# A change to a kernel

A Trainium2 kernel in raw Bass. Each change is traced through the code before it is run; then its result is given, and at the end why.

## The inputs

From the reference program:

~~~python
kernel_name = 'mk_macaron_d2_jaxref_r8_3252b5'
~~~

The reference program's inputs, by name, type and shape:

~~~text
L0_attn_x: float32 [16, 256, 128]
L0_attn_w_qkv: float32 [384, 128]
L0_attn_w_gated: float32 [128, 128]
L0_attn_w_proj: float32 [128, 128]
L0_attn_gn_weight: float32 [128]
L0_attn_gn_bias: float32 [128]
L0_ffn_rW1: float32 [128, 512]
L0_ffn_rb1: float32 [512]
L0_ffn_rW2: float32 [512, 512]
L0_ffn_rb2: float32 [512]
L0_ffn_rW3: float32 [512, 8]
L0_ffn_rb3: float32 [8]
L0_ffn_eW1: float32 [8, 128, 512]
L0_ffn_eb1: float32 [8, 512]
L0_ffn_eW2: float32 [8, 512, 128]
L0_ffn_eb2: float32 [8, 128]
L1_attn_w_qkv: float32 [384, 128]
L1_attn_w_proj: float32 [128, 128]
L1_attn_b_proj: float32 [128]
L1_ffn_wq: float32 [128, 128]
L1_ffn_wk: float32 [128, 128]
L1_ffn_wv: float32 [128, 128]
L1_ffn_wp: float32 [128, 128]
L1_ffn_wo: float32 [128, 128]
L1_ffn_ln1_g: float32 [128]
L1_ffn_ln1_b: float32 [128]
L1_ffn_ln2_g: float32 [128]
L1_ffn_ln2_b: float32 [128]
L1_ffn_sel_w: float32 [128, 32]
L1_ffn_keys: float32 [32, 128, 128]
L1_ffn_values: float32 [32, 128, 128]
~~~

## The kernel

This version passes the check below. Parts that the changes do not touch are left out, as marked.

~~~python
from contextlib import ExitStack
import numpy as np
import concourse.bass as bass
from concourse import mybir
F32 = mybir.dt.float32
F32R = mybir.dt.float32r
BF16 = mybir.dt.bfloat16
U32 = mybir.dt.uint32
ALU = mybir.AluOpType
ACT = mybir.ActivationFunctionType
AX = mybir.AxisListType
P = 128
B, T, C = 16, 256, 128
TT = T // P
# ... lines 15 to 17 left out
KH = HID // P
# ... lines 19 to 21 left out
ROWS = 96
KROWS = ROWS + 3 * H // 2
# ... lines 24 to 50 left out
def is_first(s, at=0):
    return isinstance(s, int) and s == at
def within(s, first, last):
    return not isinstance(s, int) or first <= s <= last
def before(item, n=1):
# ... lines 56 to 58 left out
def routed_ffn(nc, tag, x_sb, k, w):
    G, GT, NB = B // 2, 4, 4
    S = E0 * CAP
    SW, NW = 2 * CAP, E0 // 2
    XW = NB * CAP
    W = GT * P
    HR, KR = 4, 3
    x_g = x_sb[:, :, :].rearrange("p (g t) c -> p g t c", t=GT)
    with ExitStack() as ctx:
# ... lines 68 to 73 left out
        h1 = a.sb("h1", [P, KH, W])
        h1_hi, h1_lo = a.sb("h1_hi", [P, KH, W], F32R), a.sb("h1_lo", [P, KH, W], F32R)
        h2 = a.sb("h2", [P, KH, W])
# ... lines 77 to 84 left out
        hh = w.shared[:, 0:HR * KH * XW].rearrange("p (e j s) -> p e j s", e=HR, j=KH)
        eot = a.sb("eot", [P, NB, E0, CAP])
        eos, own = a.sb("eos", [ROWS, NB, NW, C]), a.sb("gts", [ROWS, GT, NW, P])
        stack = [k.qs[0:ROWS, n, :, :].rearrange("p h t -> p (h t)").bitcast(F32) for n in range(2)]
        gts = [stack[0].rearrange("p (t v c) -> p t v c", t=GT, v=NW), own, stack[1].rearrange("p (t v c) -> p t v c", t=GT, v=NW)]
        orders = {"ra": [], "rv": [], "ea": [], "ev": []}
        for s in range(G + 3):
# ... lines 92 to 110 left out
            for ring, half in (("ea", 0), ("ev", 1)):
                into = orders[ring]
                if closed:
                    into += [("eos", (q - 1, half)), ("eos", (q - 1, 2 + half))]
# ... lines 115 to 132 left out
        (ln_stats, ln_aggr, ln_veps, ln_rstd, xn_ready, top_ready, lg_ready, ex_ready, den_step, sc_ready, best_step,
         mask_step, off_ready, d_ready, g_ready, padded, xt_ready, h1_ready, zeroed, ks_zeroed) = [a.sem(n) for n in (
             "ln_stats ln_aggr ln_veps ln_rstd xn_ready top_ready lg_ready ex_ready den_step sc_ready best_step "
             "mask_step off_ready d_ready g_ready padded xt_ready h1_ready zeroed ks_zeroed").split()]
# ... lines 137 to 147 left out
        def _(pe):
            def turn_x(g):
                ra.free(pe, "x", g)
                pe.wait_ge(xn_ready, (g + 1) * GT)
# ... lines 152 to 154 left out
            def split_product(out, pairs):
                for j, ((w_hi, w_lo), (v_hi, v_lo)) in enumerate(pairs):
# ... lines 157 to 177 left out
            def layer2(g, m):
                ROUTE[m].free(pe, "h2", (g, m))
                chunk = slice(m * P, (m + 1) * P)
                if m == 0:
# ... lines 182 to 184 left out
                    for j in range(KH):
# ... lines 186 to 188 left out
                    for j in range(KH):
                        pe.wait_ge(h1_ready, g * KH + j + 1)
                        mm = nc.tensor.matmul(out, w.rw2_hi[:, j, chunk], h1_lo[:, j, :], start=False, stop=(j == KH - 1))
                    mm.then_inc(ROUTE[0].filled, 1)
                    return
                split_product(ROUTE[m].bank("h2", (g, m)), [((w.rw2_hi[:, j, chunk], w.rw2_lo[:, j, chunk]),
                                                             (h1_hi[:, j, :], h1_lo[:, j, :])) for j in range(KH)])\
                    .then_inc(ROUTE[m].filled, 1)
            def partial(g):
# ... lines 198 to 200 left out
                for m in range(KH):
                    ROUTE[m].done(pe, "h2", (g, m))
                for j in range(KH):
# ... lines 204 to 242 left out
            def output(q, e):
# ... lines 244 to 248 left out
                for j in range(KH):
                    mm = nc.tensor.matmul(home.bank("out", pair)[:, e % 2 * XW:(e % 2 + 1) * XW], w.ew2[:, e, j, :],
                                          hh[:, e % HR, j, :], start=(j == 0), stop=(j == KH - 1))
# ... lines 252 to 261 left out
            def turn_slots(q):
                ea.done(pe, "out", (q, 2))
                ev.done(pe, "out", (q, 3))
                for b in range(NB):
                    EXPERT[b % 2].free(pe, "eos", (q, b))
                    for v in range(NW):
                        mm = nc.tensor.transpose(EXPERT[b % 2].bank("eos", (q, b))[0:SW, v * P:(v + 1) * P],
                                                 eot[:, b, 2 * v:2 * v + 2, :], k.ident)
                    mm.then_inc(EXPERT[b % 2].filled, 1)
            def back(q, half):
                g = 2 * q + half
                ev.free(pe, "back", (q, half))
                for b in range(2):
                    EXPERT[b].done(pe, "eos", (q, 2 * half + b))
                ea.done(pe, "weights", (g, 2))
                ev.done(pe, "weights", (g, 3))
                for t in range(GT):
                    for v in range(NW):
                        mm = nc.tensor.matmul(ev.bank("back", (q, half))[:, t * P:(t + 1) * P], gts[g % KR][:, t, v, :],
                                              eos[:, 2 * half + t // TT, v, :], start=(v == 0), stop=(v == NW - 1))
# ... lines 282 to 360 left out
        def _(act):
# ... lines 362 to 395 left out
                last.then_inc(ea_taken, 1)
            def output(q, p):
                ea.full(act, "out", (q, p))
                if q and p == 0:
                    ev.full(act, "eos", (q - 1, 3))
                for n in range(2):
                    e = 2 * p + n
                    last = nc.scalar.activation(eot[:, :, e, :], ea.bank("out", (q, p))[:, n * XW:(n + 1) * XW]
                                                .rearrange("p (b s) -> p b s", b=NB), ACT.Identity, bias=w.eb2[:, e:e + 1])
                last.then_inc(ea_taken, 1)
            def take_weights(g, t):
                ea.full(act, "weights", (g, t))
                if g >= KR:
                    ev.full(act, "back", ((g - KR) // 2, (g - KR) % 2))
                nc.scalar.activation(gts[g % KR][0:SW, t, :, :].rearrange("p v c -> p (v c)"), ea.bank("weights", (g, t))[0:SW, :],
                                     ACT.Copy).then_inc(ea_taken, 1)
            def take_slots(q, b):
                ea.full(act, "eos", (q, b))
                if q:
                    ev.full(act, "back", (q - 1, 1))
                nc.scalar.activation(eos[0:SW, b, :, :].rearrange("p v c -> p (v c)"), ea.bank("eos", (q, b))[0:SW, :], ACT.Copy)\
                    .then_inc(ea_taken, 1)
            def softmax_exp(g):
                act.wait_ge(lg_ready, g + 1)
                nc.scalar.activation(ex[:, :, :], lg[:, :, :], ACT.Exp).then_inc(ex_ready, 1)
            act.wait_ge(w.layer1_loaded, w.layer1_count)
            if w.load is not None:
                nc.scalar.activation(w.rw1_hi[:, :], w.rw1[:, :], ACT.Copy).then_inc(w.router_hi_ready, 1)
            for s in range(G + 3):
                group, q, e = s - 1, (s - 2) // 2, 4 * (s % 2)
                route, given, expert, closed = s < G, 0 <= group < G, 2 <= s < G + 2, s >= 4 and s % 2 == 0
                if s == 0:
                    take_x(0)
                    act.wait_ge(w.router_loaded, w.router_count)
                    if w.load is not None:
                        nc.scalar.activation(w.rw2_hi[:, :, :], w.rw2[:, :, :], ACT.Copy).then_inc(w.router_hi_ready, 1)
# ... lines 432 to 438 stand in the diff
                        hidden(q, e)
                        hidden(q, e + 1)
                    if route:
                        route_hidden(s, "h2", 0)
                    if expert:
                        hidden(q, e + 2)
                        hidden(q, e + 3)
                    if given:
                        slots(group)
                    if expert:
                        output(q, e // 2)
                    if route:
                        route_hidden(s, "h2", 2)
                    if s < G - 1:
                        take_x(s + 1)
                else:
                    if closed:
                        take_slots(q - 1, 0)
                        take_slots(q - 1, 2)
                    if route:
                        route_hidden(s, "h2", 0)
                    if given:
                        slots(group)
                    if expert:
                        hidden(q, e)
                        hidden(q, e + 1)
                    if route:
                        route_hidden(s, "h2", 2)
                    if expert:
                        hidden(q, e + 2)
                        hidden(q, e + 3)
                    if s < G - 1:
                        take_x(s + 1)
                    if expert:
# ... lines 473 to 478 stand in the diff
                if s < G - 1:
                    route_hidden(s + 1, "h1", 0)
                    route_hidden(s + 1, "h1", 2)
                if route:
                    softmax_exp(s)
        @block.vector
        def _(dve):
            def ln_measure(g):
                if g:
                    dve.wait_ge(xn_ready, g * GT)
                if w.load is not None and g == 0:
                    dve.wait_ge(k.x_first, 16)
                if w.load is not None and g == 1:
                    dve.wait_ge(k.x_rest, 16)
                for t in range(GT):
                    nc.vector.bn_stats(stats[:, t, :], x_g[:, g, t, :]).then_inc(ln_stats, 1)
                dve.wait_ge(ln_stats, (g + 1) * GT)
                nc.vector.memset(k.idle, 0.0)
                for t in range(GT):
                    last = nc.vector.bn_aggr(mv[:, t, :], stats[:, t, :])
                last.then_inc(ln_aggr, 1)
            def ln_apply(g):
                dve.wait_ge(ln_rstd, g + 1)
                if g >= 2:
                    EXPERT[1].full(dve, "slots", (g - 2, 1))
                for t in range(GT):
                    nc.vector.tensor_scalar(xn[:, g % 2, t, :], x_g[:, g, t, :], mv[:, t, 0:1], rstd[:, t:t + 1],
                                            ALU.subtract, ALU.mult).then_inc(xn_ready, 1)
            def route_hidden(g, layer, m):
                out, bias = ((h1, w.rb1), (h2, w.rb2))[layer == "h2"]
                bank = rv.bank(layer, (g, m))
                rv.full(dve, layer, (g, m))
                if layer == "h1":
                    if g:
                        ROUTE[3].full(dve, "h2", (g - 1, 3))
                    nc.vector.tensor_scalar(h1_hi[:, m, :], bank, bias[:, m:m + 1], 0.0, ALU.add, ALU.max)
# ... lines 515 to 579 left out
            def output(q, p):
                ev.full(dve, "out", (q, p))
                if q and p == 1:
                    ev.full(dve, "eos", (q - 1, 3))
                for n in range(2):
                    e = 2 * p + n
                    last = nc.vector.tensor_scalar(eot[:, :, e, :], ev.bank("out", (q, p))[:, n * XW:(n + 1) * XW]
                                                   .rearrange("p (b s) -> p b s", b=NB), w.eb2[:, e:e + 1], None, ALU.add)
                last.then_inc(ev_taken, 1)
            def take_weights(g, t):
                ev.full(dve, "weights", (g, t))
                if g >= KR:
                    ev.full(dve, "back", ((g - KR) // 2, (g - KR) % 2))
                nc.vector.tensor_copy(gts[g % KR][0:SW, t, :, :].rearrange("p v c -> p (v c)"), ev.bank("weights", (g, t))[0:SW, :])\
                    .then_inc(ev_taken, 1)
            def take_slots(q, b):
                ev.full(dve, "eos", (q, b))
                nc.vector.tensor_copy(eos[0:SW, b, :, :].rearrange("p v c -> p (v c)"), ev.bank("eos", (q, b))[0:SW, :])\
                    .then_inc(ev_taken, 1)
            def residual(q, half):
                ev.full(dve, "back", (q, half))
                xs = x_g[:, 2 * q + half, :, :].rearrange("p t c -> p (t c)")
                nc.vector.scalar_tensor_tensor(xs, ev.bank("back", (q, half)), 0.5, xs, ALU.mult, ALU.add).then_inc(ev_taken, 1)
            dve.wait_ge(k.loaded, k.loaded_count)
            ln_measure(0)
            ln_apply(0)
            dve.wait_ge(w.layer1_loaded, w.layer1_count)
            if w.load is not None:
                dve.wait_ge(w.router_hi_ready, 1)
                nc.vector.tensor_tensor(w.rw1_lo[:, :], w.rw1[:, :], w.rw1_hi[:, :], ALU.subtract).then_inc(w.router_lo_ready, 1)
            dve.wait_ge(w.router_loaded, w.router_count)
            if w.load is not None:
                dve.wait_ge(w.router_hi_ready, 2)
                nc.vector.tensor_tensor(w.rw2_lo[:, :, :], w.rw2[:, :, :], w.rw2_hi[:, :, :], ALU.subtract)\
                    .then_inc(w.router_lo_ready, 1)
            for s in range(G + 3):
                group, q, e = s - 1, (s - 2) // 2, 4 * (s % 2)
                route, given, expert, closed = s < G, 0 <= group < G, 2 <= s < G + 2, s >= 4 and s % 2 == 0
                if s == 0:
                    route_hidden(0, "h1", 1)
                    route_hidden(0, "h1", 3)
# ... lines 621 to 628 stand in the diff
                if given:
                    softmax_divide(group)
                    pick(group)
                    mark(group)
                if s % 2:
                    if expert:
                        hidden(q, e)
                        hidden(q, e + 1)
                    if given:
                        place(group)
                    if s < G - 1:
                        ln_measure(s + 1)
                    if expert:
                        hidden(q, e + 2)
                        hidden(q, e + 3)
                    if route:
                        route_hidden(s, "h2", 1)
                    if given:
                        slots(group)
                    if s < G - 1:
                        ln_apply(s + 1)
                    if route:
                        route_hidden(s, "h2", 3)
                    if expert:
                        output(q, e // 2 + 1)
                else:
                    if closed:
                        residual(q - 1, 0)
                    if s == G + 2:
                        nc.vector.memset(stack[0][32:64, :], 0.0)
                    if given:
                        place(group)
                    if s < G - 1:
                        ln_measure(s + 1)
                    if route:
                        route_hidden(s, "h2", 1)
                    if closed:
                        residual(q - 1, 1)
                    if given:
                        slots(group)
                    if expert:
                        for n in range(4):
                            hidden(q, e + n)
                    if s < G - 1:
                        ln_apply(s + 1)
                    if route:
# ... lines 675 to 680 stand in the diff
                if s < G - 1:
                    route_hidden(s + 1, "h1", 1)
                    route_hidden(s + 1, "h1", 3)
                if route:
                    softmax_shift(s)
                if s == 0:
                    dve.wait_ge(w.experts_loaded, w.experts_count)
                    if w.load is not None:
                        w.split_positions(dve)
        @block.gpsimd
        def _(pool):
            def ln_root(g):
                pool.wait_ge(ln_aggr, g + 1)
                nc.gpsimd.tensor_tensor(veps[:, :], mv[:, :, 1], k.eps[:, 0:GT], ALU.add).then_inc(ln_veps, 1)
                pool.wait_ge(ln_veps, g + 1)
                nc.gpsimd.tensor_tensor(rstd[:, :], veps[:, :], k.minus_half[:, 0:GT], ALU.pow).then_inc(ln_rstd, 1)
            def weigh(g):
                EXPERT[1].full(pool, "slots", (g, 1))
                nc.gpsimd.tensor_tensor(d[:, :, :], d[:, :, :], sc[:, :, :].rearrange("p t e -> p (t e)").unsqueeze(2)
                                        .to_broadcast([P, GT * E0, CAP]), ALU.mult).then_inc(g_ready, 1)
            def rest_of_x(g):
                ra.done(pool, "x", g)
                if g:
                    ROUTE[3].full(pool, "h1", (g - 1, 3))
                nc.gpsimd.tensor_tensor(xt_lo[:, :], xt[:, :], xt_hi[:, :], ALU.subtract).then_inc(xt_ready, 1)
            def rest_of_h1(g, m):
                ROUTE[m].done(pool, "h1", (g, m))
                if g:
                    ROUTE[3].full(pool, "h2", (g - 1, 3))
                nc.gpsimd.tensor_tensor(h1_lo[:, m, :], h1[:, m, :], h1_hi[:, m, :], ALU.subtract).then_inc(h1_ready, 1)
            pool.wait_ge(k.loaded, k.loaded_count)
            ln_root(0)
# ... lines 713 to 721 stand in the diff
                    rest_of_x(s + 1)
                if s % 2:
                    weigh(s - 1)
# ... lines 725 to 730 stand in the diff
                        nc.gpsimd.memset(w.ws[rows, :, :, :].rearrange("p a h t -> p (a h t)"), 0.0).then_inc(w.ws_zeroed, 1)
                        pool.wait_ge(w.ws_zeroed, n + 1)
            pool.wait_ge(g_ready, G)
            if w.load is not None:
                for n, rows in enumerate((slice(32, 64), slice(64, ROWS))):
                    nc.gpsimd.memset(k.ks[rows, :, :, :].rearrange("p a h t -> p (a h t)"), 0.0).then_inc(ks_zeroed, 1)
                    pool.wait_ge(ks_zeroed, n + 1)
            for n, (last, tile, rows) in enumerate((((G // 2 - 2, 1), stack[1], slice(32, 64)), ((G // 2 - 2, 1), stack[1], slice(64, ROWS)),
                                                    ((G // 2 - 1, 0), stack[0], slice(64, ROWS)))):
                EXPERT[1].full(pool, "back", last)
                nc.gpsimd.memset(tile[rows, :], 0.0).then_inc(zeroed, 1)
                pool.wait_ge(zeroed, n + 1)
class Desk:
    def __init__(self, psum, filled, emptied, fills, banks):
        self.psum, self.filled, self.emptied, self.banks = psum, filled, emptied, banks
        self.fills = fills
    def _place(self, it, name):
        s, par = it
        present = [n for n, first in self.fills if within(s, first, first + B - 1)]
        if isinstance(s, int):
            n = sum(1 for u in range(s) for _, first in self.fills if within(u, first, first + B - 1))
            return n + present.index(name), n + present.index(name)
        all_, late = len(self.fills), sum(first for _, first in self.fills)
        at = present.index(name)
        return s * all_ - late + at, (par + 4) * all_ - late + at
    def nth(self, it, name):
        return self._place(it, name)[0] + 1
    def bank(self, it, name):
        return self.psum[:, self._place(it, name)[1] % self.banks, :]
    def done(self, it, name):
        return self.nth(it, name) + self.banks
class Pipeline:
    LAST = B + 2
    @staticmethod
    def start(it):
# ... lines 766 to 779 left out
def heads_of(v):
    def at(vm, par, t):
        whole = vm[:, par, t, :, :]
# ... lines 783 to 797 left out
class Bench:
    def __init__(self, psum, filled, emptied, order, banks=2):
        self.psum, self.filled, self.emptied, self.order, self.banks = psum, filled, emptied, order, banks
        self.place = {item: n for n, item in enumerate(order)}
        self.turn = {}
        for n, (name, i) in enumerate(order):
# ... lines 804 to 813 left out
def retention(nc, tag, x_sb, k, io):
    x_b = x_sb[:, :, :].rearrange("p (b t) c -> p b t c", t=TT)
    NS, DB, AR, SB, VB = 16, 3, 3, 5, 4
    LAST = B + 4
    with ExitStack() as ctx:
# ... lines 819 to 830 left out
        vm = a.sb("vm", [P, VB, TT, QUAD, C])
# ... lines 832 to 846 left out
        emptied.update(q=desk_turned, k=desk_turned)
        desk = Bench(a.ps("desk", [P, 2, 512]), a.sem("desk_filled"), emptied, order)
        (loaded, vm_zero, ln_stats, ln_aggr, ln_veps, ln_rstd, xn_ready, q_ready, k_ready, part0, rest0,
         part1, parts_ready, bounced, stacked, sd_filled, so_filled, masked, copied, av_done, y_stats, y_aggr, dm_ready,
         qv_ready, y_veps, y_rstd, ga_ready, nb_ready, yn_ready, gated_ready, x_done, gnw_ready) = [a.sem(n) for n in (
             "loaded vm_zero ln_stats ln_aggr ln_veps ln_rstd xn_ready q_ready k_ready part0 rest0 "
# ... lines 853 to 861 left out
        def _(sp):
# ... lines 863 to 866 left out
            for i in range(B):
# ... lines 868 to 875 left out
                for u, dst in enumerate((qs, ks)):
# ... lines 877 to 880 left out
        def _(pe):
            def scores(i, r, half):
# ... lines 883 to 888 left out
                for j in range(QUAD):
                    h = j * QUAD + r
                    mm = nc.tensor.matmul(sd[:, n % DB, j, :], ks[0:ROWS, par, h, block_], qs[0:ROWS, par, h, block_], start=True,
# ... lines 892 to 898 left out
                for j in range(QUAD):
                    h = j * QUAD + r
                    mm = nc.tensor.matmul(so[:, j, :], ks[0:ROWS, par, h, 0:P], qs[0:ROWS, par, h, P:T], start=True, stop=True)
                mm.then_inc(so_filled, 1)
            def values(i, r):
# ... lines 904 to 910 left out
                for j in range(QUAD):
                    q = slice(j * QUAD * HD, (j + 1) * QUAD * HD)
                    nc.tensor.matmul(y_ps[q, i % 2, 0:T], vm[:, i % VB, 0, r, q], att[:, n % AR, j, :],
                                     start=(r == 0), stop=False, skip_group_check=True)
                for j in range(QUAD):
                    q = slice(j * QUAD * HD, (j + 1) * QUAD * HD)
                    mm = nc.tensor.matmul(y_ps[q, i % 2, P:T], vm[:, i % VB, 1, r, q], att1[:, n % AR, j, :],
                                          start=False, stop=(r == QUAD - 1), skip_group_check=True)
                mm.then_inc(av_done, 1)
            def project(s, n):
                i = at(s, n, 6)
                if i is not None:
                    pe.wait_ge(xn_ready, (i + 1) * TT)
# ... lines 924 to 980 left out
            pe.wait_ge(vm_zero, 1)
# ... lines 982 to 994 left out
        def _(act):
# ... lines 996 to 1003 left out
            def small(s, n):
# ... lines 1005 to 1049 left out
                if i is not None:
# ... lines 1051 to 1053 left out
                    for t in range(TT):
                        last = copy(heads_of((vm, i % VB, t)),
# ... lines 1056 to 1063 left out
            act.wait_ge(vm_zero, 1)
# ... lines 1065 to 1072 left out
        def _(dve):
            def measure(i):
                if i:
                    dve.wait_ge(xn_ready, i * TT)
# ... lines 1077 to 1116 left out
                    nc.vector.bn_aggr(ymv[:, :], ystats[:, :]).then_inc(y_aggr, 1)
                i = at(s, n, 11)
                if i is not None:
                    desk.full(dve, "q", i)
                    if i:
                        dve.wait_ge(q_ready, i)
                    nc.vector.tensor_tensor(qp[:, :, :].rearrange("p u t -> p (u t)"), desk.bank("q", i),
                                            rope[:, 0:2, :].rearrange("p u t -> p (u t)"), ALU.mult).then_inc(desk_turned, 1)
                i = at(s, n, 4 * NS + 2)
                if i is not None:
                    desk.done(dve, "gm", i)
                    nc.vector.tensor_tensor(dmean[:, :], ymv[:, 0:1], mean[:, :], ALU.subtract).then_inc(dm_ready, 1)
                    dve.wait_ge(dm_ready, i + 1)
                    if i:
                        desk.full(dve, "gv", i - 1)
                    nc.vector.scalar_tensor_tensor(qv[:, :], dmean[:, :], dmean[:, 0:1], ymv[:, 1:2], ALU.mult,
                                                   ALU.add).then_inc(qv_ready, 1)
                i = at(s, n, 13)
                if i is not None:
                    desk.full(dve, "k", i)
                    if i:
                        dve.wait_ge(k_ready, i)
                    nc.vector.tensor_tensor(kp[:, :, :].rearrange("p u t -> p (u t)"), desk.bank("k", i),
                                            rope[:, 2:4, :].rearrange("p u t -> p (u t)"), ALU.mult).then_inc(desk_turned, 1)
            dve.wait_ge(k.loaded, k.loaded_count)
            measure(0)
            dve.wait_ge(loaded, LOADS)
            nc.vector.tensor_scalar(gnw[:, 1:2], gnw[:, 0:1], -1.0, None, ALU.mult).then_inc(gnw_ready, 1)
            dve.wait_ge(gnw_ready, 1)
            for s in range(LAST + 1):
                for n in range(NS):
                    for r in range(QUAD):
                        for half in range(2):
                            i = at(s, n, 43 + 4 * r + 2 * half)
                            if i is not None:
                                mask(i, r, half)
# ... lines 1153 to 1160 stand in the diff
                pool.wait_ge(ln_veps, i + 1)
                nc.gpsimd.tensor_tensor(rstd[:, :], veps[:, :], k.minus_half[:, 0:TT], ALU.pow).then_inc(ln_rstd, 1)
                pool.wait_ge(ln_rstd, i + 1)
                if i:
                    desk.full(pool, "xt", i - 1)
                for t in range(TT):
                    nc.gpsimd.tensor_scalar(xn[:, t, :], x_b[:, i, t, :], mv[:, t, 0:1], rstd[:, t:t + 1], ALU.subtract,
                                            ALU.mult).then_inc(xn_ready, 1)
            def small(s, n):
                i = at(s, n, 4 * NS + 6)
                if i is not None:
                    desk.done(pool, "gv", i)
                    nc.gpsimd.tensor_tensor(veps_y[:, :], var[:, :], k.eps[:, 0:1], ALU.add).then_inc(y_veps, 1)
                    pool.wait_ge(y_veps, i + 1)
                    if i:
                        pool.wait_ge(ga_ready, i)
                    nc.gpsimd.tensor_tensor(rstd_y[:, :], veps_y[:, :], k.minus_half[:, 0:1], ALU.pow)\
                        .then_inc(y_rstd, 1)
                i = at(s, n, NS + 2)
                if i is not None:
                    pool.wait_ge(part0, i + 1)
                    if i:
                        pool.wait_ge(part1, i)
                    nc.gpsimd.tensor_tensor(rest[:, :, :], qk[:, :, :], parts[:, i % 2, 0, :, :], ALU.subtract)\
                        .then_inc(rest0, 1)
                i = at(s, n, NS + 5)
                if i is not None:
                    pool.wait_ge(part1, i + 1)
                    nc.gpsimd.tensor_tensor(parts[:, i % 2, 2, :, :], rest[:, :, :], parts[:, i % 2, 1, :, :],
                                            ALU.subtract).then_inc(parts_ready, 1)
                i = at(s, n, -NS + 8)
                if i is not None:
                    normal(i)
                i = at(s, n, 5 * NS)
                if i is not None:
                    desk.done(pool, "o", i)
                    nc.gpsimd.tensor_tensor(x_b[:, i, :, :], x_b[:, i, :, :], ob[:, :, :], ALU.add).then_inc(x_done, 1)
                i = at(s, n, 12)
                if i is not None:
                    desk.done(pool, "q", i)
                    if i:
                        pool.wait_ge(rest0, i)
                        pool.wait_ge(part0, i)
                    nc.gpsimd.tensor_tensor(qk[:, 0, :], qp[:, 0, :], qp[:, 1, :], ALU.add).then_inc(q_ready, 1)
                i = at(s, n, 14)
                if i is not None:
                    desk.done(pool, "k", i)
# ... lines 1208 to 1213 stand in the diff
def head_at(hs):
    return (hs % QUAD) * QUAD + hs // QUAD
def positions_weights(nc, a, io, w):
    w.selw, w.ln = a.sb("selw", [P, E1]), a.sb("ln", [P, 4])
    w.ws = a.sb("ws", [ROWS, 2, H, C], BF16)
    w.small_loaded, w.small_count = a.sem("small_loaded"), 32
    w.wp_loaded, w.wp_split, w.wp_bounced, w.ws_stacked, w.ws_zeroed = [a.sem(n) for n in (
        "wp_loaded", "wp_split", "wp_bounced", "ws_stacked", "ws_zeroed")]
    scratch = nc.dram_tensor("wp_scratch", (6, P, C), BF16, kind="Internal").ap()
    def load(sp):
        sp.dma_start(w.wp[:, :, :], io["wp"]).then_inc(w.wp_loaded, 16)
        sp.dma_start(w.selw[:, :], io["selw"]).then_inc(w.small_loaded, 16)
        sp.dma_start(w.ln[:, :], io["ln"]).then_inc(w.small_loaded, 16)
        sp.wait_ge(w.wp_split, 4)
        sp.dma_start(scratch.rearrange("n c f -> c n f"), w.wp_parts[:, :, :, :].rearrange("c n u f -> c (n u) f"))\
            .then_inc(w.wp_bounced, 16)
        sp.wait_ge(w.wp_bounced, 16)
        sp.wait_ge(w.ws_zeroed, 2)
        for first, run in RUNS:
            for u in range(2):
                sp.dma_start(w.ws[first * HD:(first + run) * HD, u, :, :].rearrange("s h f -> s (h f)"),
                             slots_of(scratch[u], run, 2 * P * C, C)).then_inc(w.ws_stacked, 16)
        sp.wait_ge(w.small_loaded, w.small_count)
        sp.wait_ge(w.ws_stacked, STACKED)
    def split(dve):
        dve.wait_ge(w.wp_loaded, 16)
        nc.vector.tensor_copy(w.wp_parts[:, 0, :, :], w.wp[:, :, :]).then_inc(w.wp_split, 1)
        dve.wait_ge(w.wp_split, 1)
        nc.vector.tensor_tensor(w.wp_rest[:, :, :], w.wp[:, :, :], w.wp_parts[:, 0, :, :], ALU.subtract)\
            .then_inc(w.wp_split, 1)
        dve.wait_ge(w.wp_split, 2)
        nc.vector.tensor_copy(w.wp_parts[:, 1, :, :], w.wp_rest[:, :, :]).then_inc(w.wp_split, 1)
        dve.wait_ge(w.wp_split, 3)
        nc.vector.tensor_tensor(w.wp_parts[:, 2, :, :], w.wp_rest[:, :, :], w.wp_parts[:, 1, :, :], ALU.subtract)\
            .then_inc(w.wp_split, 1)
    w.load_positions, w.split_positions = load, split
# ... lines 1250 to 1263 left out
class Forerun:
    COUNT = 2
    QK, REST = (14, 27), (17, 29)
    def __init__(self, nc, a, tag, x_sb, k, io, room):
# ... lines 1268 to 1283 left out
        (self.loaded, self.wq_scaled, self.ln_stats, self.ln_aggr, self.ln_veps, self.ln_rstd, self.xn_ready, self.filled, self.taken,
         self.rest0, self.part1, self.parts_ready, self.bounced, self.stacked) = [a.sem(n) for n in (
             "loaded wq_scaled ln_stats ln_aggr ln_veps ln_rstd xn_ready filled taken rest0 part1 parts_ready bounced "
# ... lines 1287 to 1298 left out
    def read(self, sp, i):
        sp.wait_ge(self.bounced, (i + 1) * BOUNCED)
        for u, dst in enumerate((self.k.qs, self.k.ks)):
# ... lines 1302 to 1306 left out
    def tensor(self, pe, e, bank):
        nc = self.nc
        for i in range(self.COUNT):
            if e == 8 + 12 * i:
                pe.wait_ge(self.xn_ready, (i + 1) * TT)
# ... lines 1312 to 1347 left out
    def vector(self, dve, e):
# ... lines 1349 to 1353 left out
        for i in range(self.COUNT):
            if e == 1 + 12 * i:
                if i:
                    dve.wait_ge(self.xn_ready, i * TT)
# ... lines 1358 to 1364 left out
            if e == 6 + 12 * i:
                dve.wait_ge(self.ln_rstd, i + 1)
                if i:
                    dve.wait_ge(self.filled, 3 * i - 2)
                for t in range(TT):
                    nc.vector.tensor_scalar(self.xn[:, t, :], self.x_b[:, i, t, :], self.mv[:, t, 0:1], self.rstd[:, t:t + 1],
                                            ALU.subtract, ALU.mult).then_inc(self.xn_ready, 1)
# ... lines 1372 to 1382 left out
    def gpsimd(self, pool, e):
        nc = self.nc
        for i in range(self.COUNT):
            if e == 2 + 12 * i:
# ... lines 1387 to 1389 left out
                nc.gpsimd.tensor_tensor(self.rstd[:, :], self.veps[:, :], self.k.minus_half[:, 0:TT], ALU.pow)\
                    .then_inc(self.ln_rstd, 1)
def plain_attention(nc, tag, x_sb, k, io, begun, lead, room):
    x_b = x_sb[:, :, :].rearrange("p (b t) c -> p b t c", t=TT)
    NS, NB, VB, SB, PB = 16, 3, 4, 2, 3
    SCORES, TURNED = 2 * NS, 3 * NS + 2
    HALF = H // 2
# ... lines 1397 to 1399 left out
    with ExitStack() as ctx:
# ... lines 1401 to 1409 left out
        vm = a.sb("vm", [P, VB, TT, QUAD, C])
# ... lines 1411 to 1429 left out
        ln_stats, ln_aggr, ln_veps, ln_rstd, xn_ready, rest0, part1, parts_ready, bounced, stacked = (
            begun.ln_stats, begun.ln_aggr, begun.ln_veps, begun.ln_rstd, begun.xn_ready, begun.rest0, begun.part1,
            begun.parts_ready, begun.bounced, begun.stacked)
        (loaded, picked, vm_zero, vm_ready, ones_set, ones_copied, third_clear, sr_filled, nm_ready, split, mf_clear, st_filled, pr_ready, av_done, y_copied,
         rz_ready, bias_added, x_done) = [a.sem(n) for n in (
             "loaded picked vm_zero vm_ready ones_set ones_copied third_clear sr_filled nm_ready split mf_clear st_filled pr_ready av_done y_copied "
# ... lines 1436 to 1445 left out
        def at(s, n, slot, first=0):
            i = batch(s, slot // NS) if n == slot % NS else None
            return i if i is not None and i >= first else None
# ... lines 1449 to 1452 left out
        def _(sp):
# ... lines 1454 to 1458 left out
            for tile, zeros in ((q3, k.qs), (k3, k.ks)):
                sp.dma_start(tile[USED:ROWS, :, :], zeros[USED:ROWS, 0, :, :]).then_inc(third_clear, 16)
            sp.wait_ge(ones_set, 2)
            for tile in (k.ks[ROWS:KROWS, 1, :, :], k3[ROWS:KROWS, :, :]):
                sp.dma_start(tile, k.ks[ROWS:KROWS, 0, :, :]).then_inc(ones_copied, 16)
            def move(i, half):
# ... lines 1465 to 1467 left out
                sp.dma_start(queries(i)[ROWS:KROWS, half * HALF:(half + 1) * HALF, :],
                             mrow[0:TOP, half, :].unsqueeze(1).to_broadcast([TOP, HALF, T])).then_inc(moved[half], 16)
            for s in range(MADE, B + 3):
# ... lines 1471 to 1474 left out
                if MADE <= s < B:
# ... lines 1476 to 1482 left out
                    for u, dst in enumerate((queries(s), keys(s))):
# ... lines 1484 to 1497 left out
        def _(pe):
            def scores(i, n):
# ... lines 1500 to 1507 left out
                for x in range(2):
                    h = QUAD * r + 2 * jj + x
                    mm = nc.tensor.matmul(sr[:, g % SB, x * T:(x + 1) * T], queries(i)[0:ROWS, h, t * P:(t + 1) * P],
                                          keys(i)[0:ROWS, h, :], start=True, stop=True)
# ... lines 1512 to 1528 left out
            def values(i, r):
# ... lines 1530 to 1537 left out
                for t in range(TT):
                    for j in range(QUAD):
                        q = slice(j * QUAD * HD, (j + 1) * QUAD * HD)
                        mm = nc.tensor.matmul(y_ps[q, r // 2 * T:(r // 2 + 1) * T], vm[:, i % VB, t, r, q], pts[r % 2][:, t, j, :],
# ... lines 1542 to 1544 left out
            def project(s, n):
# ... lines 1546 to 1555 left out
                if i is not None:
                    pe.wait_ge(xn_ready, (i + 1) * TT)
# ... lines 1558 to 1589 left out
                if i is not None:
                    pe.wait_ge(lead.xn_ready, (i + 1) * TT)
# ... lines 1592 to 1637 left out
        def _(act):
# ... lines 1639 to 1648 left out
            def pick_rows():
                act.wait_ge(picked, 16)
                for half in range(2):
                    copy(k.ks[ROWS:KROWS, 0, half * HALF:(half + 1) * HALF, :],
                         pick[ROWS:KROWS, :].unsqueeze(2).to_broadcast([TOP, HALF, T])).then_inc(ones_set, 1)
            def spread_values(i):
                act.wait_ge(vm_zero, 3)
                for t in range(TT):
                    last = copy(heads_of((vm, i, t)),
                                begun.v[:, i, t * P:(t + 1) * P].rearrange("p (j r d) -> p r j d", r=QUAD, d=HD))
                last.then_inc(vm_ready, 1)
            def small(s, n):
# ... lines 1661 to 1680 left out
                if i is not None:
                    desk.full(act, "v", i)
                    if i == MADE:
                        act.wait_ge(vm_zero, 3)
                    if i >= VB:
                        act.wait_ge(av_done, (i - VB + 1) * QUAD)
                    for t in range(TT):
                        last = copy(heads_of((vm, i % VB, t)),
# ... lines 1689 to 1745 left out
        def _(dve):
            def measure(i):
                if i:
                    dve.wait_ge(xn_ready, i * TT)
# ... lines 1750 to 1811 left out
        def _(pool):
            def normal(i):
# ... lines 1814 to 1816 left out
                nc.gpsimd.tensor_tensor(rstd[:, :], veps[:, :], k.minus_half[:, 0:TT], ALU.pow).then_inc(ln_rstd, 1)
                pool.wait_ge(ln_rstd, i + 1)
                if i > MADE:
                    desk.full(pool, "xt", i - 1)
                for t in range(TT):
                    nc.gpsimd.tensor_scalar(xn[:, t, :], x_b[:, i, t, :], mv[:, t, 0:1], rstd[:, t:t + 1], ALU.subtract,
                                            ALU.mult).then_inc(xn_ready, 1)
            def split_maxima(i, half):
# ... lines 1825 to 1829 left out
                first, second, third = (mf[:, half, :, n * HALF:(n + 1) * HALF] for n in range(3))
# ... lines 1831 to 1834 left out
                nc.gpsimd.tensor_tensor(first, whole, r1[:, :, :], ALU.subtract).then_inc(split, 1)
# ... lines 1836 to 1880 left out
            def clear_values():
                nc.gpsimd.memset(vm[:, :, :, :, :].rearrange("p v t r c -> p (v t r c)"), 0.0).then_inc(vm_zero, 1)
                pool.wait_ge(vm_zero, 1)
                whole = vm[:, :, :, :, :]
                for first in (16, 2 * C):
                    nc.gpsimd.memset(bass.AP(whole.tensor, whole.offset + first, [list(whole.ap[0]), [QUAD * C, VB * TT], [C + 1, 2],
                                                                                 [QUAD * HD, QUAD]]), 1.0).then_inc(vm_zero, 1)
# ... lines 1888 to 1892 left out
class Lead:
    def __init__(self, nc, a, tag, x_sb, k, w, io):
# ... lines 1895 to 1905 left out
        self.vm = a.sb("vm", [P, 2, TT, QUAD, C])
        self.scratch = nc.dram_tensor(f"{tag}_scratch", (2, 2, 6, P, T), BF16, kind="Internal").ap()
        (self.loaded, self.wq_scaled, self.vm_zero, self.pe_split, self.ln_stats, self.ln_aggr, self.ln_veps, self.ln_rstd,
         self.ln_minus, self.ln_shift, self.src_ready, self.xn_ready, self.rest1, self.part2, self.parts_ready, self.bounced, self.stacked, self.passed) = [
             a.sem(n) for n in (
                 "loaded wq_scaled vm_zero pe_split ln_stats ln_aggr ln_veps ln_rstd ln_minus ln_shift src_ready xn_ready "
# ... lines 1912 to 1927 left out
    def read(self, sp, i):
        sp.wait_ge(self.bounced, (i + 1) * BOUNCED)
        for u, dst in enumerate((self.k.qs, self.k.ks)):
# ... lines 1931 to 1936 left out
    def clear(self, dve):
        nc = self.nc
        nc.vector.memset(self.vm[:, :, :, :, :].rearrange("p a b c d -> p (a b c d)"), 0.0).then_inc(self.vm_zero, 1)
# ... lines 1940 to 1953 left out
    def root(self, pool, i):
        nc, k = self.nc, self.k
        pool.wait_ge(self.ln_aggr, i + 1)
        if i:
            pool.wait_ge(self.src_ready, i * TT)
            pool.wait_ge(self.xn_ready, i * TT)
# ... lines 1960 to 1964 left out
        nc.gpsimd.tensor_tensor(self.rstd[:, :, :].rearrange("p u t -> p (u t)"), self.veps[:, :, :].rearrange("p u t -> p (u t)"),
                                k.minus_half[:, 0:2 * TT], ALU.pow).then_inc(self.ln_rstd, 1)
        pool.wait_ge(self.ln_minus, i + 1)
        pool.wait_ge(self.ln_rstd, i + 1)
# ... lines 1969 to 1975 left out
    def normal_twice(self, act, i):
        act.wait_ge(self.ln_shift, i + 1)
        for t in range(TT):
            self.nc.scalar.activation(self.xn[:, t, :], self.x_b[:, i, t, :], ACT.Identity, scale=self.rstd[:, 1, t:t + 1],
                                      bias=self.nb[:, 1, t:t + 1]).then_inc(self.xn_ready, 1)
# ... lines 1981 to 2007 left out
    def take_values(self, act, i, bank):
        if i == 0:
            act.wait_ge(self.vm_zero, 1)
        for t in range(TT):
            last = self.nc.scalar.activation(heads_of((self.vm, i % 2, t)),
# ... lines 2013 to 2024 left out
class Opening:
    CHUNK, GT = 8, 4
# ... lines 2027 to 2046 left out
    def fetch(self, sp):
        for n, name in enumerate(("keys", "values")):
# ... lines 2049 to 2060 left out
    def high_parts(self, pool):
# ... lines 2062 to 2065 left out
        first = self.tiles[:, 0:self.GT // TT, :]
        nc.gpsimd.tensor_copy(self.x_hi[:, :].rearrange("p (b c) -> p b c", c=T), first).then_inc(self.x_hi_ready, 1)
        pool.wait_ge(self.x_hi_ready, 1)
        nc.gpsimd.tensor_tensor(self.x_lo[:, :].rearrange("p (b c) -> p b c", c=T), first,
# ... lines 2070 to 2131 left out
def relative_attention(nc, tag, x_sb, k, io, w, opening, lead=None):
# ... lines 2133 to 2136 left out
    with ExitStack() as ctx:
        a = Pool_(nc, ctx, tag)
        led, lead = lead is not None, lead or Lead(nc, a, f"{tag}l", x_sb, k, w, io)
        xt, src, vm, yn, turn, pe_hi, pe_lo, wo = (lead.xt, lead.src, lead.vm, lead.yn, lead.turn, lead.pe_hi, lead.pe_lo, lead.wo)
        stacked, vm_zero, pe_split = lead.stacked, lead.vm_zero, lead.pe_split
# ... lines 2142 to 2171 left out
        def relating(it, n, ahead=AHEAD):
# ... lines 2173 to 2177 left out
        def later_than(b, first):
            return not isinstance(b[0], int) or b[0] >= first
# ... lines 2180 to 2201 left out
        def _(pe):
# ... lines 2203 to 2207 left out
            def relate(b, hs):
# ... lines 2209 to 2213 left out
                for u in range(2):
                    mm = nc.tensor.matmul(out[:, u * T:(u + 1) * T], w.ws[:, u, h, :], qs[0:ROWS, lead.buffer(b[0]), h, :],
                                          start=True, stop=True)
                mm.then_inc(ur.filled, 1)
            def scores(b, n):
# ... lines 2219 to 2222 left out
                for x in range(2):
                    h = (2 * jj + x) * QUAD + r
                    out = sr.bank(b, n)[:, x * T:(x + 1) * T]
                    nc.tensor.matmul(out, qs[0:ROWS, lead.buffer(b[0]), h, t * P:(t + 1) * P], ks[0:ROWS, lead.buffer(b[0]), h, :],
# ... lines 2227 to 2242 left out
            def values(b, r):
# ... lines 2244 to 2247 left out
                for st in range(TT):
                    for j in range(QUAD):
                        q = slice(j * QUAD * HD, (j + 1) * QUAD * HD)
                        mm = nc.tensor.matmul(y_ps[q, 0:T], vm[:, b[0] % 2, st, r, q], pts[:, r % 2, st, j, :],
# ... lines 2252 to 2254 left out
            def small(it, n):
# ... lines 2256 to 2272 left out
                if n == AT["xt"] and b:
                    pe.wait_ge(lead.xn_ready, b[0] * TT + TT)
# ... lines 2275 to 2288 left out
            def step(it):
                if attend(it) and is_first(attend(it)[0]):
                    pe.wait_ge(vm_zero, 1)
# ... lines 2292 to 2507 left out
def mixture(nc, tag, x_sb, k, io, x2t, gates, opening, then=None, out=None):
    G, GT, HB, RB, GB, SB = 8, 4, 4, 3, 2, 4
    LAG, W = 3, GT * P
    CHUNK, LOADED = 8, 4
    N = G * E1
    with ExitStack() as ctx:
# ... lines 2514 to 2516 left out
        halves = {name: (a.sb(f"{name}_hi", [P, E1 - first, P], F32R), a.sb(f"{name}_lo", [P, E1 - first, P], F32R))
                  for name, first in (("keys", CHUNK), ("values", 0))}
# ... lines 2519 to 2541 left out
        ORDER = {item: n for n, item in enumerate(CHUNKS)}
# ... lines 2543 to 2549 left out
        def chunk_of(name, part, c):
            first = c - (CHUNK if name == "keys" else 0)
            return halves[name][part][:, first:first + CHUNK, :]
# ... lines 2553 to 2788 left out
def load_x(nc, k, x, x_sb, w):
    with ExitStack() as ctx:
        a = Pool_(nc, ctx, "load")
        table_in = a.sem("table_in")
        x_t, first = x.rearrange("b (t p) c -> p (b t) c", p=P), 4
        def load_rest(sp):
            sp.dma_start(x_sb[:, first:, :], x_t[:, first:, :]).then_inc(k.x_rest, 16)
# ... lines 2796 to 2798 left out
        def _(sp):
            sp.dma_start(k.table[:, :], k.source).then_inc(table_in, 16)
            sp.dma_start(x_sb[:, 0:first, :], x_t[:, 0:first, :]).then_inc(k.x_first, 16)
# ... lines 2802 to 2811 left out
def layer0_weights(nc, a, io, w):
    w.shared = a.sb("shared", [P, max(HID + KH * HID, 4 * KH * 4 * CAP)])
    w.rw1 = w.shared[:, 0:HID]
    w.rw2 = w.shared[:, HID:HID + KH * HID].rearrange("p (j h) -> p j h", j=KH)
    w.rw3_in, w.rw3, w.rw3_ready = a.sb("rw3_in", [P, KH, E0]), a.sb("rw3", [P, KH, 32]), a.sem("rw3_ready")
    w.rb1, w.rb2, w.rb3 = a.sb("rb1", [P, KH]), a.sb("rb2", [P, KH]), a.sb("rb3", [P, E0])
    w.ew1, w.ew2 = a.sb("ew1", [P, E0, HID]), a.sb("ew2", [P, E0, KH, C])
    w.eb1, w.eb2 = a.sb("eb1", [P, E0, KH]), a.sb("eb2", [P, E0])
    w.rw1_hi, w.rw1_lo = a.sb("rw1_hi", [P, HID], F32R), a.sb("rw1_lo", [P, HID], F32R)
    w.rw2_hi, w.rw2_lo = a.sb("rw2_hi", [P, KH, HID], F32R), a.sb("rw2_lo", [P, KH, HID], F32R)
# ... lines 2822 to 2890 left out
def layouts(v):
# ... lines 2892 to 2898 left out
    out = {
        "x": v["L0_attn_x"],
        "rW1": v["L0_ffn_rW1"], "rb1": col(v["L0_ffn_rb1"]),
        "rW2": v["L0_ffn_rW2"].reshape(KH, P, HID).transpose(1, 0, 2), "rb2": col(v["L0_ffn_rb2"]),
        "rW3": v["L0_ffn_rW3"].reshape(KH, P, E0).transpose(1, 0, 2), "rb3": v["L0_ffn_rb3"],
        "eW1": v["L0_ffn_eW1"].transpose(1, 0, 2),
        "eb1": v["L0_ffn_eb1"].reshape(E0, KH, P).transpose(2, 0, 1),
        "eW2": v["L0_ffn_eW2"].reshape(E0, KH, P, C).transpose(2, 0, 1, 3), "eb2": v["L0_ffn_eb2"].T,
# ... lines 2907 to 2929 left out
~~~

## The check

Each version is built for the chip and then run in the instruction-level simulator with its race detector on. The run must end, and the outputs must be finite and agree with the reference within bounds. A version can fail by a data race, a semaphore race, a deadlock, NaN or inf, wrong values, a read of memory that it has not written, or a refusal by the build. The simulator fills memory that was never written with NaN and refuses most reads of bytes that still belong to an earlier tile.

## Change 1, to the kernel above

~~~diff
--- before.py
+++ after.py
@@ -432,7 +432,6 @@
                     route_hidden(0, "h1", 0)
                     route_hidden(0, "h1", 2)
                 if s == 1:
-                    act.wait_ge(padded, 1 + KR)
                     act.wait_ge(w.experts_loaded, w.experts_count)
                 if s % 2:
                     if expert:
@@ -473,6 +472,8 @@
                         output(q, e // 2)
                 if route:
                     take_partial(s)
+                if s == 1:
+                    act.wait_ge(padded, 1 + KR)
                 if given:
                     take_weights(group, 0)
                     take_weights(group, 2)
@@ -621,8 +622,6 @@
                     if w.load is not None:
                         nc.vector.memset(w.rw3[:, :, E0:32], 0.0)
                         nc.vector.tensor_copy(w.rw3[:, :, 0:E0], w.rw3_in[:, :, :]).then_inc(w.rw3_ready, 1)
-                    for n, tile in enumerate([eos] + gts):
-                        nc.vector.memset(tile[64:ROWS, :, :, :].rearrange("p b v c -> p (b v c)"), 0.0).then_inc(padded, 1)
                 if closed:
                     take_slots(q - 1, 1)
                     take_slots(q - 1, 3)
@@ -675,6 +674,8 @@
                         route_hidden(s, "h2", 3)
                     if expert:
                         output(q, e // 2 + 1)
+                if s == 1:
+                    dve.wait_ge(padded, 1 + KR)
                 if given:
                     take_weights(group, 1)
                     take_weights(group, 3)
@@ -713,9 +714,17 @@
             rest_of_x(0)
             for m in range(KH):
                 rest_of_h1(0, m)
+            def pad(first):
+                for n in (first, first + 1):
+                    nc.gpsimd.memset(([eos] + gts)[n][64:ROWS, :, :, :].rearrange("p b v c -> p (b v c)"), 0.0).then_inc(padded, 1)
+                    pool.wait_ge(padded, n + 1)
             for s in range(G + 1):
                 if s < G - 1:
                     ln_root(s + 1)
+                if s == 0:
+                    pool.wait_ge(h1_ready, KH)
+                    pool.wait_ge(ln_rstd, 2)
+                    pad(0)
                 if s and s % 2 == 0:
                     weigh(s - 1)
                 if s < G - 1:
@@ -725,6 +734,9 @@
                 if s < G - 1:
                     for m in range(KH):
                         rest_of_h1(s + 1, m)
+                if s == 0:
+                    pool.wait_ge(h1_ready, 2 * KH)
+                    pad(2)
                 if s == 1 and w.load is not None:
                     pool.wait_ge(h1_ready, 3 * KH)
                     for n, rows in enumerate((slice(32, 64), slice(64, ROWS))):
@@ -1153,8 +1165,6 @@
                     small(s, n)
         @block.gpsimd
         def _(pool):
-            nc.gpsimd.memset(vm[:, :, :, :, :].rearrange("p v t r c -> p (v t r c)"), 0.0).then_inc(vm_zero, 1)
-            pool.wait_ge(vm_zero, 1)
             def normal(i):
                 pool.wait_ge(ln_aggr, i + 1)
                 nc.gpsimd.tensor_tensor(veps[:, :], mv[:, :, 1], k.eps[:, 0:TT], ALU.add).then_inc(ln_veps, 1)
@@ -1208,6 +1218,9 @@
                     nc.gpsimd.tensor_tensor(qk[:, 1, :], kp[:, 0, :], kp[:, 1, :], ALU.add).then_inc(k_ready, 1)
             pool.wait_ge(k.loaded, k.loaded_count)
             normal(0)
+            pool.wait_ge(xn_ready, TT)
+            nc.gpsimd.memset(vm[:, :, :, :, :].rearrange("p v t r c -> p (v t r c)"), 0.0).then_inc(vm_zero, 1)
+            pool.wait_ge(vm_zero, 1)
             for s in range(LAST + 1):
                 for n in range(NS):
                     small(s, n)
~~~

### Trace

1. Hunks, in order.
 - ACT, s == 1 top: `act.wait_ge(padded, 1 + KR)` is removed there.
 - ACT, lower in the same pass: the same wait is added after `take_partial(s)`, before `take_weights(group, 0)`.
 - DVE, s == 0: four memsets of rows 64:96 of eos and three gts tiles, each incrementing `padded`, are removed.
 - DVE, s == 1: `dve.wait_ge(padded, 1 + KR)` is added before `take_weights(group, 1)`.
 - Pool, s == 0: `pad(0)` comes after `ln_root(1)`, behind waits on `h1_ready` and `ln_rstd`.
 - Pool, s == 0: `pad(2)` comes after `rest_of_h1(1, m)`, behind a wait on `h1_ready`.
 - retention, Pool: the memset of `vm` and its wait move from the head of the program to after `normal(0)`, behind `xn_ready`.

2. ACT wait moved. KR = 3, so the value is 4. Which ACT instruction could touch a padded byte between the old place and the new one? At s = 1: route is true, group = 0 so given is true, expert is false (2 <= s fails), closed is false (s >= 4 fails). ACT runs `route_hidden(1, "h2", 0)`, `slots(0)`, `route_hidden(1, "h2", 2)`, `take_x(2)`, `take_partial(1)`. The destinations visible for these are h2 tiles, xt and slots products. The printed writers of eos and gts are `take_slots` and `take_weights`. `take_slots` needs closed, so s = 4 at the earliest; the first `take_weights` is the one directly under the new wait. The bodies of `slots` and `take_partial` are left out. The ACT side holds on the printed lines.

3. DVE memsets removed, DVE wait added. Formerly `take_weights(0, 1)` wrote `gts[0][0:SW, 1, ...]` after same-queue memsets. SW = 2 * CAP; CAP is left out, so rows 64 and up may be shared between the pad and the data. With the memset on another engine, a write-after-write order is needed. DVE at s = 1 runs the odd branch and then `dve.wait_ge(padded, 1 + KR)` ahead of `take_weights(group, 1)`. For later groups (g = 1 into own, g = 2 into stack[1], g = 3 again into stack[0]) the same wait is already behind DVE. `take_slots(q - 1, 1)` first runs at s = 4. Every DVE write of these tiles follows value 4.

4. Did the removed memsets also separate two DVE instructions that depend on each other? Before them stand `nc.vector.memset(w.rw3[:, :, E0:32], 0.0)` and the copy into `w.rw3[:, :, 0:E0]`. After them at s = 0 comes the even branch: closed, given and expert are false, so `ln_measure(1)`, which opens with `dve.wait_ge(xn_ready, GT)` and reads x_g. It reads nothing of rw3. No read-after-write pair loses its spacer, and `rw3_ready` still rides on the copy.

5. Pool `pad(0)`: n = 0 and 1. `([eos] + gts)[0]` is eos and `[1]` is gts[0], the stack[0] view of `k.qs[0:96, 0]`. `pad(2)`: n = 2 is own, n = 3 is stack[1]. All four tiles are covered once, rows 64:96, the same expression that the DVE used. Operands are SBUF, F32 (stack is bitcast to F32), 32 partitions from 64. The PSUM page bars GpSimd from PSUM; none is touched. Pool already memsets `tile[rows, :]` of the stacks at the end, so the form is legal.

6. Semaphore values: is there one source for `padded`? Its printed increments are the four Pool memsets, and each is followed by `pool.wait_ge(padded, n + 1)`: 1, 2, 3, 4 in turn. The Trainium skill's GPSIMD page warns that consecutive Pool instructions are no barrier between Q7 cores; here each memset is waited on before the next. Value 4 therefore means all four landed, and no other increment can meet it. The new waits `h1_ready` KH and 2 * KH and `ln_rstd` 2 are met by increments from Pool itself, in `rest_of_h1` and `ln_root`: after groups 0 and 1, h1_ready is KH and then 2 * KH; after `ln_root(0)` and `ln_root(1)`, ln_rstd is 2. The existing `3 * KH` wait at s = 1 still follows `rest_of_h1(2, m)`.

7. Can the moved pads close a cycle? ACT and DVE stop at s = 1 until `pad(2)`. Before it Pool needs: `ln_aggr` 2, from DVE `ln_measure(1)` in s = 0; `ra.done(pool, "x", 1)`, from ACT `take_x(1)` in s = 0; `ROUTE[3].full(pool, "h1", (0, 3))` and `"h2", (0, 3)`, filled by PE for group 0; `ROUTE[m].done(pool, "h1", (1, m))`, from ACT and DVE `route_hidden(1, "h1", m)` at the end of s = 0. All of these sit ahead of the s = 1 waits on their queues. The PE order is partly left out, but its group 0 h2 and group 1 h1 serve those s = 0 consumers in any case. `weigh(0)`, needed for `weights` of group 0, comes in Pool's s = 1, after `pad(2)`, and is no precondition of `padded`. DVE `ln_apply(1)` waits `ln_rstd` 2, which precedes `pad(0)`. There is no cycle.

8. Does PE read the pad rows in order? `back(q, half)` reads all rows of `gts[g % KR]` and `eos`, after `ea.done(pe, "weights", (g, 2))`, `ev.done(pe, "weights", (g, 3))` and the eos done waits. Those counts are raised by ACT and DVE instructions issued after their wait on 4, so the zeroing precedes the read through them. A NaN from an unwritten row is excluded by the same chain.

9. Could another agent hold `k.qs` or eos bytes while Pool writes? Inside this block the other printed writers of the stacks are the DVE memset `stack[0][32:64, :]` at s == G + 2 (other rows, late) and the Pool memsets at the end, behind `EXPERT[1].full(pool, "back", last)`. The end clearing of `k.ks` under `w.load` concerns ks, not qs. The place of `w.wp_parts` and `w.wp_rest`, used by `split_positions` at the end of DVE's s = 0, is left out. The stack views span `k.qs[0:96, n]` for both n, and the pads must stay clean to the end, so a scratch there would already spoil the earlier version; still, those lines are unseen.

10. retention. Pool now does: wait `k.loaded`, `normal(0)`, `xn_ready` TT, memset vm, wait `vm_zero` 1. `normal(0)` needs `ln_aggr` 1 from DVE `measure(0)`, which DVE issues after `k.loaded` alone; with i = 0 it skips `desk.full(pool, "xt", ...)`. ACT and PE keep `act.wait_ge(vm_zero, 1)` and `pe.wait_ge(vm_zero, 1)`, and nothing in `normal(0)` waits on them. So the memset is reached. xn_ready gets TT increments from `normal(0)` and the next ones only in the loop, after the memset. ACT's first copy into vm and PE's first `values` read both follow `vm_zero`. The loop's Pool work never reads vm. The delay costs time only.

11. Weighing. Python names in `pad` (`eos`, `gts`, `padded`, `pool`) are all in scope. No space grows. The riskiest new access is Pool's memset of `gts[0]` rows 64:96 against DVE's `take_weights(0, 1)` on perhaps the same rows; `dve.wait_ge(padded, 1 + KR)` closes it, with ACT's twin wait for `take_weights(0, 0)`. What remains is unseen lines only. The forecast is a pass.

Verdict before the run: it passes the check (chance of passing: 91 in 100).

### Result

The version passed the check.

## Why change 1 passed

A near version failed with a data race:

~~~text
RaceCondition: Serialization hazard (Pool instruction with Q7 core 4 writing SBUF partitions 64-79 then Pool instruction with Q7 core 0 writing SBUF partitions 64-79): the earlier instruction is Pool instruction #14 and engine Pool is only synchronized with Pool instructions through #13 when the current instruction issues; two Q7 cores both reading, or both writing, the same 16 SBUF partitions at the same time can corrupt data and hang the Pool engine (seen on trn2 hardware). Make the Pool engine wait for the earlier instruction's completion before it issues the current one.
Earlier instruction:
[cut]
~~~

From that version to this one:

~~~diff
--- before.py
+++ after.py
@@ -724,4 +724,5 @@
                 if s == 0:
                     pool.wait_ge(h1_ready, KH)
+                    pool.wait_ge(ln_rstd, 2)
                     pad(0)
                 if s and s % 2 == 0:
~~~

The place that could most easily have broken is `pad(0)`, right behind `ln_root(1)` on Pool. The `ALU.pow` instruction there writes `rstd[:, :]` from partition 0, so core 4 has partitions 64-79. `pad(0)` memsets rows `64:ROWS`. Pool counts cores from the operand's start partition, so there core 0 has 64-79.

Two cores then write one group of 16 partitions. Different addresses do not help, and Pool queue order does not hold one core for another. The rule comes from the message; the core counting above explains its numbers.

`pool.wait_ge(ln_rstd, 2)` holds the memset until the second `pow` is complete. The near version lacks only that line, and its message names core 4, then core 0, both writing 64-79. Pool instruction #14 is likely this `pow`; the pair itself is cut. `pool.wait_ge(h1_ready, KH)` covers the earlier `rest_of_h1` but not `pow`, which increments `ln_rstd`.

The other pads are ordered by `pool.wait_ge(padded, n + 1)` and `pool.wait_ge(h1_ready, 2 * KH)`.

On a chip. No chip run of this version is shown, and a pass in the simulator leaves that open.

The trace in hindsight. The forecast was right. Steps 3, 6 and 7 carry the pass for the tiles, the counts and the deadlock question. The core hazard was not traced: step 6 says "each memset is waited on before the next", which covers pad against pad, and treats `ln_rstd` 2 only as a value that can be met. It does not ask which Pool write sits just before `pad(0)`, and step 11 ranks the DVE order first. Steps 2, 7 and 9 rested partly on left-out lines; the pass settles the doubts about the `slots` and `take_partial` bodies and about the bytes of `k.qs`, for the simulator only.

To carry over. When a memset that starts at partition 64 moves onto Pool, check that Pool waits for completion of the preceding Pool instruction writing those partitions from another start partition, even where the buffers differ.
